# A change to a kernel

A Trainium2 kernel in Tile for eight cores. Each change is traced through the code before it is run; then its result is given, and at the end why.

## The inputs

From the reference program:

~~~python
kernel_name = 'mk_flamingo_gated_d1_seqx_r4_6d0349'
~~~

The reference program's inputs, by name, type and shape, before any split over the cores:

~~~text
x: bfloat16 [4, 512, 256]
ctx_1024: bfloat16 [4, 1024, 256]
g_xattn: bfloat16 [1]
g_ffn: bfloat16 [1]
L0_xattn_Wq: bfloat16 [256, 256]
L0_xattn_bq: bfloat16 [256]
L0_xattn_Wk: bfloat16 [256, 256]
L0_xattn_bk: bfloat16 [256]
L0_xattn_Wv: bfloat16 [256, 256]
L0_xattn_bv: bfloat16 [256]
L0_xattn_Wo: bfloat16 [256, 256]
L0_xattn_bo: bfloat16 [256]
L0_ffn_gate_w: bfloat16 [256, 8]
L0_ffn_gate_b: bfloat16 [8]
L0_ffn_sw1: bfloat16 [1, 256, 512]
L0_ffn_sb1: bfloat16 [1, 512]
L0_ffn_sw2: bfloat16 [1, 256, 256]
L0_ffn_sb2: bfloat16 [1, 256]
L0_ffn_rw1: bfloat16 [8, 256, 512]
L0_ffn_rb1: bfloat16 [8, 512]
L0_ffn_rw2: bfloat16 [8, 256, 256]
L0_ffn_rb2: bfloat16 [8, 256]
~~~

## The kernel

This version passes the check below. Lines that stand in the diff are not repeated here, as marked.

~~~python
import numpy as np
import concourse.bass as bass
from concourse import mybir
from concourse.libnrt import (
    PhysicalAddress,
    get_dma_mask_from_physical,
    logical_to_physical_core_id,
)
BF = mybir.dt.bfloat16
FP = mybir.dt.float32
FR = mybir.dt.float32r
HF = mybir.dt.float16
AF = mybir.ActivationFunctionType
ALU = mybir.AluOpType
P = 128
NE = 9
def input_shard_spec():
    return {
        "x": (("core_a", "core_b"), "hbm", None),
        "ctx_1024": (("core_a", "core_b"), None, None),
    }
def kernel(tc, ins, outs):
    nc = tc.nc
    out = outs[0].rearrange("b s d -> (b s) d")
    with (
        tc.tile_pool(name="const", bufs=1) as cp,
        tc.tile_pool(name="work", bufs=2) as wp,
        tc.tile_pool(name="ptp", bufs=3) as ptp,
        tc.tile_pool(name="ps_s", bufs=2, space=bass.MemoryType.PSUM) as ps_s,
# ... lines 30 to 330 stand in the diff
~~~

## The check

Each version is built for the chip and then run in the instruction-level simulator with its race detector on. The run must end, and the outputs must be finite and agree with the reference within bounds. A version can fail by a data race, a semaphore race, a deadlock, NaN or inf, wrong values, a read of memory that it has not written, or a refusal by the build. The simulator fills memory that was never written with NaN and refuses most reads of bytes that still belong to an earlier tile. Tile gives a tile its slot at its first write; tiles of one tag take their slots in the order in which the code first writes them, while other ready work may be reordered; a deadlock over slots is found when the kernel is built.

## Change 1, to the kernel above

~~~diff
--- before.py
+++ after.py
@@ -30,301 +30,396 @@
         tc.tile_pool(name="ps_o", bufs=1, space=bass.MemoryType.PSUM) as ps_o,
         tc.tile_pool(name="ps_w", bufs=3, space=bass.MemoryType.PSUM) as ps_w,
     ):
-        def bank(shape, dt=FP):
-            return ps_w.tile(shape, dt, tag="w", name="w")
-        x_sb = cp.tile([P, 2, 256], BF, name="x_sb")
-        nc.scalar.dma_start(out=x_sb[:], in_=ins["x"][0].rearrange("(h p) d -> p h d", p=P))
-        rows = cp.tile([40, P], BF, name="rows")
-        nc.scalar.dma_start(out=rows[0:2, :], in_=ins["L0_xattn_bq"].rearrange("(c p) -> c p", p=P))
-        wT = {}
-        ctxT = cp.tile([P, 2, 1024], BF, name="ctxT")
-        def load_wT(n):
-            t = cp.tile([P, 2, 256], BF, name="wT_" + n)
+        with tc.manual_schedule():
+            body(tc, nc, ins, out, cp, wp, ptp, ps_s, ps_o, ps_w)
+def body(tc, nc, ins, out, cp, wp, ptp, ps_s, ps_o, ps_w):
+    def bank(shape, dt=FP):
+        return ps_w.tile(shape, dt, tag="w", name="w")
+    def const(shape, dt, name):
+        return cp.tile(shape, dt, name=name)
+    row = lambda n: ins[n].rearrange("(a b) -> a b", a=1)
+    half = lambda n: ins[n].rearrange("(c p) d -> p c d", p=P)
+    x_sb = const([P, 2, 256], BF, "x_sb")
+    ctx = const([P, 8, 256], BF, "ctx")
+    wn = {n: const([P, 2, 256], BF, "wn_" + n) for n in ("Wk", "Wq", "Wv", "Wo")}
+    xs = ins["x"][0].rearrange("(h p) d -> p h d", p=P)
+    cs = ins["ctx_1024"][0].rearrange("(k p) d -> p k d", p=P)
+    nc.sync.dma_start(out=x_sb[:, 0, :], in_=xs[:, 0, :])
+    nc.scalar.dma_start(out=wn["Wk"][:], in_=half("L0_xattn_Wk"))
+    nc.sync.dma_start(out=ctx[:, 0:2, :], in_=cs[:, 0:2, :])
+    nc.scalar.dma_start(out=wn["Wq"][:], in_=half("L0_xattn_Wq"))
+    nc.sync.dma_start(out=ctx[:, 2:4, :], in_=cs[:, 2:4, :])
+    nc.sync.dma_start(out=ctx[:, 4:8, :], in_=cs[:, 4:8, :])
+    nc.sync.dma_start(out=wn["Wv"][:], in_=half("L0_xattn_Wv"))
+    nc.sync.dma_start(out=x_sb[:, 1, :], in_=xs[:, 1, :])
+    nc.sync.dma_start(out=wn["Wo"][:], in_=half("L0_xattn_Wo"))
+    nc.scalar.preload_act_table(AF.Exp)
+    ident32 = const([P, P], FP, "ident32")
+    ident = const([P, P], BF, "ident")
+    identh = const([P, P], HF, "identh")
+    hm = const([P, 8], FP, "hm")
+    nc.gpsimd.memset(ident32[:], 1.0)
+    nc.gpsimd.affine_select(out=ident32[:], in_=ident32[:], compare_op=ALU.is_equal, fill=0.0, base=0, pattern=[[-1, P]], channel_multiplier=1)
+    brow = const([P, 3, 256], BF, "brow")
+    nc.vector.memset(brow[:], 0.0)
+    nc.gpsimd.dma_start(out=brow[0:1, 0, :], in_=row("L0_xattn_bq"))
+    nc.gpsimd.dma_start(out=brow[0:1, 1, :], in_=row("L0_xattn_bv"))
+    nc.gpsimd.memset(hm[:], 1.0)
+    nc.gpsimd.affine_select(out=hm[:], in_=hm[:], compare_op=ALU.is_ge, fill=0.0, base=0, pattern=[[-16, 8]], channel_multiplier=1)
+    nc.gpsimd.affine_select(out=hm[:], in_=hm[:], compare_op=ALU.is_ge, fill=0.0, base=15, pattern=[[16, 8]], channel_multiplier=-1)
+    mhalf = const([P, 2], FP, "mhalf")
+    nc.vector.memset(mhalf[:], -0.5)
+    ebase = const([P, 8], FP, "ebase")
+    nc.vector.memset(ebase[:], float(np.e))
+    nc.vector.tensor_copy(ident[:], ident32[:])
+    nc.vector.tensor_copy(identh[:], ident32[:])
+    V = const([P, 8, 16, 17], BF, "V")
+    nc.vector.memset(V[:, :, :, 16:17], 1.0)
+    b1_pad = const([P, 512], BF, "b1_pad")
+    b2_pad = const([P, 256], BF, "b2_pad")
+    nc.vector.memset(b1_pad[:], 0.0)
+    nc.vector.memset(b2_pad[:], 0.0)
+    one0 = lambda n: ident[:, 0:1].to_broadcast([P, n])
+    gts = const([P, 2], BF, "gts")
+    gateb = const([P, 8], BF, "gateb")
+    gatew = const([P, 2, 8], BF, "gatew")
+    w1 = const([P, 2, NE, 512], BF, "w1")
+    w2 = const([P, 2, NE, 256], BF, "w2")
+    nc.sync.dma_start(out=brow[0:1, 2, :], in_=row("L0_xattn_bo"))
+    nc.sync.dma_start(out=gts[:, 0:1], in_=row("g_xattn").to_broadcast([P, 1]))
+    nc.sync.dma_start(out=gts[:, 1:2], in_=row("g_ffn").to_broadcast([P, 1]))
+    nc.sync.dma_start(out=gateb[:], in_=row("L0_ffn_gate_b").to_broadcast([P, 8]))
+    nc.sync.dma_start(out=gatew[:], in_=ins["L0_ffn_gate_w"].rearrange("(c p) e -> p c e", p=P))
+    nc.sync.dma_start(out=b1_pad[0:8, :], in_=ins["L0_ffn_rb1"][:, :])
+    nc.sync.dma_start(out=b1_pad[8:9, :], in_=ins["L0_ffn_sb1"][:, :])
+    nc.sync.dma_start(out=b2_pad[0:8, :], in_=ins["L0_ffn_rb2"][:, :])
+    nc.sync.dma_start(out=b2_pad[8:9, :], in_=ins["L0_ffn_sb2"][:, :])
+    for c in range(2):
+        nc.sync.dma_start(out=w1[:, c, 8, :], in_=ins["L0_ffn_sw1"][0][c * P:(c + 1) * P, :])
+    for c in range(2):
+        nc.sync.dma_start(out=w1[:, c, 0:8, :], in_=ins["L0_ffn_rw1"][:, c * P:(c + 1) * P, :].rearrange("e p f -> p e f"))
+    for c in range(2):
+        nc.sync.dma_start(out=w2[:, c, 8, :], in_=ins["L0_ffn_sw2"][0][c * P:(c + 1) * P, :])
+        nc.sync.dma_start(out=w2[:, c, 0:8, :], in_=ins["L0_ffn_rw2"][:, c * P:(c + 1) * P, :].rearrange("e p f -> p e f"))
+    def norm(src, dst):
+        st = wp.tile([P, 6], FP, tag="st", name="st")
+        mv = wp.tile([P, 2], FP, tag="mv", name="mv")
+        ve = wp.tile([P, 1], FP, tag="ve", name="ve")
+        rs = wp.tile([P, 1], FP, tag="rs", name="rs")
+        nc.vector.bn_stats(st[:], src)
+        nc.vector.bn_aggr(mv[:], st[:])
+        nc.vector.tensor_scalar(ve[:], mv[:, 1:2], 1e-5, None, op0=ALU.add)
+        nc.gpsimd.tensor_tensor(rs[:], ve[:], mhalf[:, 0:1], op=ALU.pow)
+        nc.vector.tensor_scalar(dst, src, mv[:, 0:1], rs[:], op0=ALU.subtract, op1=ALU.mult)
+    wT = {n: const([P, 2, 256], BF, "wT_" + n) for n in ("Wk", "Wq", "Wv")}
+    woR = const([P, 2, 256], FR, "woR")
+    ctxT = const([P, 2, 1024], BF, "ctxT")
+    KT = const([P, 2, 1024], BF, "KT")
+    QT = const([P, 2, 2, P], BF, "QT")
+    QX = const([P, 2, 2, 8, P], BF, "QX")
+    xn = const([P, 2, 256], HF, "xn")
+    xnT = const([P, 2, 2, P], HF, "xnT")
+    def t_weight(n, copy):
+        pt = bank([P, 2, 256], BF)
+        for o in range(2):
             for c in range(2):
-                nc.sync.dma_start_transpose(t[:, c, :], ins["L0_xattn_" + n][:, c * P:(c + 1) * P])
-            wT[n] = t
-        load_wT("Wk")
-        for c in range(2):
-            nc.sync.dma_start_transpose(ctxT[:, c, :], ins["ctx_1024"][0][:, c * P:(c + 1) * P])
-        load_wT("Wq")
-        load_wT("Wv")
-        load_wT("Wo")
-        eye = np.eye(P, dtype=np.float32)
-        hmask = (np.arange(P)[:, None] // 16 == np.arange(8)[None, :]).astype(np.float32)
-        ident_d = nc.inline_tensor(eye, name="ident_f32")
-        hm_d = nc.inline_tensor(hmask, name="hmask_f32")
-        ident = cp.tile([P, P], BF, name="ident")
-        nc.gpsimd.dma_start(out=ident[:], in_=ident_d[:, :])
-        ident32 = cp.tile([P, P], FP, name="ident32")
-        nc.gpsimd.dma_start(out=ident32[:], in_=ident_d[:, :])
-        identh = cp.tile([P, P], HF, name="identh")
-        nc.vector.tensor_copy(identh[:], ident[:])
-        hm = cp.tile([P, 8], FP, name="hm")
-        nc.gpsimd.dma_start(out=hm[:], in_=hm_d[:, :])
-        nc.scalar.dma_start(out=rows[2:4, :], in_=ins["L0_xattn_bv"].rearrange("(c p) -> c p", p=P))
-        nc.scalar.dma_start(out=rows[4:36, :], in_=ins["L0_ffn_rb1"].rearrange("e (c p) -> (e c) p", p=P))
-        nc.scalar.dma_start(out=rows[36:40, :], in_=ins["L0_ffn_sb1"].rearrange("e (c p) -> (e c) p", p=P))
-        gts = cp.tile([P, 2], BF, name="gts")
-        nc.gpsimd.dma_start(out=gts[:, 0:1], in_=ins["g_xattn"].rearrange("(a b) -> a b", a=1).to_broadcast([P, 1]))
-        nc.gpsimd.dma_start(out=gts[:, 1:2], in_=ins["g_ffn"].rearrange("(a b) -> a b", a=1).to_broadcast([P, 1]))
-        gateb = cp.tile([P, 8], BF, name="gateb")
-        nc.gpsimd.dma_start(out=gateb[:], in_=ins["L0_ffn_gate_b"].rearrange("(a b) -> a b", a=1).to_broadcast([P, 8]))
-        gatew = cp.tile([P, 2, 8], BF, name="gatew")
-        nc.gpsimd.dma_start(out=gatew[:], in_=ins["L0_ffn_gate_w"].rearrange("(c p) e -> p c e", p=P))
-        bo_pad = cp.tile([P, 256], BF, name="bo_pad")
-        b2_pad = cp.tile([P, 256], BF, name="b2_pad")
-        nc.vector.memset(bo_pad[:], 0.0)
-        nc.vector.memset(b2_pad[:], 0.0)
-        nc.gpsimd.dma_start(out=bo_pad[0:1, :], in_=ins["L0_xattn_bo"].rearrange("(a b) -> a b", a=1))
-        nc.gpsimd.dma_start(out=b2_pad[0:8, :], in_=ins["L0_ffn_rb2"][:, :])
-        nc.gpsimd.dma_start(out=b2_pad[8:9, :], in_=ins["L0_ffn_sb2"][:, :])
-        w1 = cp.tile([P, 2, NE, 512], BF, name="w1")
-        w2 = cp.tile([P, 2, NE, 256], BF, name="w2")
-        for c in range(2):
-            nc.sync.dma_start(out=w1[:, c, 8, :], in_=ins["L0_ffn_sw1"][0][c * P:(c + 1) * P, :])
-        for c in range(2):
-            nc.sync.dma_start(out=w1[:, c, 0:8, :], in_=ins["L0_ffn_rw1"][:, c * P:(c + 1) * P, :].rearrange("e p f -> p e f"))
-        for c in range(2):
-            nc.sync.dma_start(out=w2[:, c, 8, :], in_=ins["L0_ffn_sw2"][0][c * P:(c + 1) * P, :])
-            nc.sync.dma_start(out=w2[:, c, 0:8, :], in_=ins["L0_ffn_rw2"][:, c * P:(c + 1) * P, :].rearrange("e p f -> p e f"))
-        mhalf = cp.tile([P, 2], FP, name="mhalf")
-        nc.vector.memset(mhalf[:], -0.5)
-        V = cp.tile([P, 8, 16, 17], BF, name="V")
-        nc.vector.memset(V[:, :, :, 16:17], 1.0)
-        onesrow = cp.tile([P, P], BF, name="onesrow")
-        nc.vector.memset(onesrow[:], 0.0)
-        nc.vector.memset(onesrow[0:1, :], 1.0)
-        recv = cp.tile([P, 2, 8, 256], BF, name="recv")
+                nc.tensor.transpose(pt[:, c, o * P:(o + 1) * P], wn[n][:, o, c * P:(c + 1) * P], ident[:])
+        copy(wT[n][:] if n in wT else woR[:], pt[:])
+    def t_ctx(k0, k1, copies):
+        n = (k1 - k0) * P
+        for c in range(2):
+            pt = bank([P, n], BF)
+            for k in range(k0, k1):
+                nc.tensor.transpose(pt[:, (k - k0) * P:(k - k0 + 1) * P], ctx[:, k, c * P:(c + 1) * P], ident[:])
+            copies[c](ctxT[:, c, k0 * P:k1 * P], pt[:])
+    def t_x(h):
+        norm(x_sb[:, h, :], xn[:, h, :])
+    def t_x2(h):
+        pt = bank([P, 2, P], HF)
+        for c in range(2):
+            nc.tensor.transpose(pt[:, c, :], xn[:, h, c * P:(c + 1) * P], identh[:])
+        nc.vector.tensor_copy(xnT[:, h, :, :], pt[:])
+    def proj_k(m, k0, k1, copy):
+        n = (k1 - k0) * P
+        pk = bank([P, n])
+        for c in range(2):
+            nc.tensor.matmul(pk[:], lhsT=wT["Wk"][:, c, m * P:(m + 1) * P], rhs=ctxT[:, c, k0 * P:k1 * P], start=c == 0, stop=c == 1)
+        copy(KT[:, m, k0 * P:k1 * P], pk[:])
+    def proj_q(m, hv):
+        pq = bank([P, P])
+        nc.tensor.matmul(pq[:], lhsT=brow[:, 0, m * P:(m + 1) * P], rhs=one0(P), start=True, stop=False)
+        for c in range(2):
+            nc.tensor.matmul(pq[:], lhsT=wT["Wq"][:, c, m * P:(m + 1) * P], rhs=xnT[:, hv, c, :], start=False, stop=c == 1)
+        nc.vector.tensor_copy(QT[:, m, hv, :], pq[:])
+    def expand_q(m, hv, hs, act=()):
+        for h in hs:
+            if h in act:
+                nc.scalar.activation(QX[:, m, hv, h, :], QT[:, m, hv, :], AF.Copy, scale=hm[:, h:h + 1])
+            else:
+                nc.vector.tensor_scalar(QX[:, m, hv, h, :], QT[:, m, hv, :], hm[:, h:h + 1], None, op0=ALU.mult)
+    def proj_v(k2, copy):
+        pv = bank([P, 2, 256])
+        for i in range(2):
+            kt = 2 * k2 + i
+            nc.tensor.matmul(pv[:, i, :], lhsT=one0(P), rhs=brow[:, 1, :], start=True, stop=False)
+            for c in range(2):
+                nc.tensor.matmul(pv[:, i, :], lhsT=ctxT[:, c, kt * P:(kt + 1) * P], rhs=wT["Wv"][:, c, :], start=False, stop=c == 1)
+        copy(
+            V[:, 2 * k2:2 * k2 + 2, :, 0:16].rearrange("p a h d -> p (a h) d"),
+            pv[:].rearrange("p a (h d) -> p (a h) d", d=16))
+    def order(g):
+        hv, r = divmod(g, 16)
+        m, r = divmod(r, 8)
+        ktp, hq = divmod(r, 2)
+        return hv, m, ktp, hq
+    Sb, Pb, Ob = {}, {}, {}
+    def score(g):
+        hv, m, ktp, hq = order(g)
+        S = Sb[g] = ps_s.tile([P, 2, 4, P], FP, tag="S", name="S")
+        for i in range(2):
+            kt = 2 * ktp + i
+            nc.tensor.matmul(S[:, i, :, :], lhsT=KT[:, m, kt * P:(kt + 1) * P], rhs=QX[:, m, hv, 4 * hq:4 * hq + 4, :], start=True, stop=True)
+    def expo(g):
+        Pb[g] = ptp.tile([P, 2, 4, P], BF, tag="pt", name="pt")
+        nc.scalar.activation(Pb[g][:], Sb.pop(g)[:], AF.Exp, scale=0.25)
+    def pv(g):
+        hv, m, ktp, hq = order(g)
+        if g % 16 == 0:
+            Ob[hv] = ps_o.tile([P, 16, 17], FP, tag="O", name="O")
+        O, pt = Ob[hv], Pb.pop(g)
+        for i in range(2):
+            kt = 2 * ktp + i
+            for h in range(4):
+                head = m * 8 + hq * 4 + h
+                first = g % 16 == 0 and i == 0 and h == 0
+                nc.tensor.matmul(O[:, head, :], lhsT=pt[:, i, h, :], rhs=V[:, kt, head, :], start=first, stop=kt == 7, skip_group_check=True)
+    tg = const([P, 2], FP, "tg")
+    D = [dict() for _ in range(2)]
+    dv_copy = nc.vector.tensor_copy
+    ac_copy = nc.scalar.copy
+    def out_a(hv):
+        O = Ob[hv]
+        rc = wp.tile([P, 16], FP, tag="rc", name="rc")
+        nc.vector.reciprocal(rc[:], O[:, :, 16])
+        at = D[hv]["at"] = wp.tile([P, 16, 16], FP, tag="at", name="at")
+        nc.vector.tensor_tensor(at[:], O[:, :, 0:16], rc[:].unsqueeze(2).to_broadcast([P, 16, 16]), op=ALU.mult)
+    def out_b(hv):
+        pa = bank([P, 2, P])
+        for c in range(2):
+            nc.tensor.transpose(pa[:, c, :], D[hv]["at"][:, 8 * c:8 * c + 8, :].rearrange("p h d -> p (h d)"), ident32[:])
+        aT = D[hv]["aT"] = wp.tile([P, 2, P], FR, tag="aT", name="aT")
+        (ac_copy if hv else dv_copy)(aT[:], pa[:])
+    def out_c(hv):
+        po = bank([P, 256])
+        nc.tensor.matmul(po[:], lhsT=one0(P), rhs=brow[:, 2, :], start=True, stop=False)
+        for c in range(2):
+            nc.tensor.matmul(po[:], lhsT=D[hv]["aT"][:, c, :], rhs=woR[:, c, :], start=False, stop=c == 1)
+        x1 = D[hv]["x1"] = wp.tile([P, 256], FP, tag="x1", name="x1")
+        nc.vector.scalar_tensor_tensor(x1[:], po[:], tg[:, 0:1], x_sb[:, hv, :], op0=ALU.mult, op1=ALU.add)
+        xn2 = D[hv]["xn2"] = wp.tile([P, 256], HF, tag="xn2", name="xn2")
+        norm(x1[:], xn2[:])
+    def out_d(hv):
+        px = bank([P, 2, P], HF)
+        for c in range(2):
+            nc.tensor.transpose(px[:, c, :], D[hv]["xn2"][:, c * P:(c + 1) * P], identh[:])
+        xT = D[hv]["xT"] = wp.tile([P, 2, P], HF, tag="xT", name="xT")
+        (ac_copy if hv else dv_copy)(xT[:], px[:])
+    def gate_a(hv):
+        xT = D[hv]["xT"]
+        pg = bank([P, 8])
+        for c in range(2):
+            nc.tensor.matmul(pg[:], lhsT=xT[:, c, :], rhs=gatew[:, c, :], start=c == 0, stop=c == 1)
+        lg = wp.tile([P, 8], FP, tag="lg", name="lg")
+        nc.vector.tensor_tensor(lg[:], pg[:], gateb[:], op=ALU.add)
+        m8 = wp.tile([P, 8], FP, tag="m8", name="m8")
+        nc.vector.max(m8[:], lg[:])
+        ld = wp.tile([P, 8], FP, tag="ld", name="ld")
+        nc.vector.tensor_scalar(ld[:], lg[:], m8[:, 0:1], None, op0=ALU.subtract)
+        ex = wp.tile([P, 8], FP, tag="ex", name="ex")
+        nc.gpsimd.tensor_tensor(ex[:], ebase[:], ld[:], op=ALU.pow)
+        mk = wp.tile([P, 8], FP, tag="mk", name="mk")
+        nc.vector.tensor_scalar(mk[:], lg[:], m8[:, 1:2], None, op0=ALU.is_ge)
+        D[hv].update(ex=ex, mk=mk)
+    def gate_b(hv):
+        ex, mk = D[hv]["ex"], D[hv]["mk"]
+        sm = wp.tile([P, 1], FP, tag="sm", name="sm")
+        nc.vector.tensor_reduce(sm[:], ex[:], axis=mybir.AxisListType.X, op=ALU.add)
+        rm = wp.tile([P, 1], FP, tag="rm", name="rm")
+        nc.vector.reciprocal(rm[:], sm[:])
+        cw = D[hv]["cw"] = wp.tile([P, NE], BF, tag="cw", name="cw")
+        nc.vector.scalar_tensor_tensor(cw[:, 0:8], ex[:], rm[:], mk[:], op0=ALU.mult, op1=ALU.mult)
+        cwB = D[hv]["cwB"] = wp.tile([P, 8, P], BF, tag="cwB", name="cwB")
+        for q in range(2):
+            pb = bank([P, 4, P])
+            for e in range(4):
+                nc.tensor.matmul(pb[:, e, :], lhsT=cw[:, 4 * q + e:4 * q + e + 1].to_broadcast([P, P]), rhs=ident[:], start=True, stop=True)
+            (ac_copy if hv else dv_copy)(cwB[:, 4 * q:4 * q + 4, :], pb[:])
+        pw = bank([NE, P], BF)
+        nc.tensor.transpose(pw[:], cw[:], ident[:])
+        nc.vector.tensor_copy(cwT[hv][0:NE, :], pw[:])
+    cwT = [const([P, P], BF, "cwT%d" % i) for i in range(2)]
+    H = [const([P, NE, 2, P], BF, "H%d" % i) for i in range(2)]
+    yo = [const([P, 256], BF, "yo%d" % i) for i in range(2)]
+    def bias1(ab, e):
+        for f in range(4):
+            nc.tensor.matmul(ab[:, f, :], lhsT=b1_pad[:, f * P:(f + 1) * P], rhs=ident[:, e:e + 1].to_broadcast([P, P]), start=f == 0, stop=False, skip_group_check=True)
+    def up(ab, e, hv):
+        for f in range(4):
+            for c in range(2):
+                nc.tensor.matmul(ab[:, f, :], lhsT=w1[:, c, e, f * P:(f + 1) * P], rhs=D[hv]["xT"][:, c, :], start=False, stop=c == 1, skip_group_check=True)
+    def act(ab, es, hv, silu):
+        n = len(es)
+        sg = wp.tile([P, n, 2, P], BF, tag="sg%d" % n, name="sg")
+        if silu:
+            nc.scalar.activation(sg[:], ab[:, :, 0:2, :], AF.Silu)
+        else:
+            th = wp.tile([P, n, 2, P], BF, tag="th%d" % n, name="th")
+            nc.scalar.activation(th[:], ab[:, :, 0:2, :], AF.Tanh, scale=0.5)
+            nc.gpsimd.tensor_scalar(sg[:], th[:], 0.5, 0.5, op0=ALU.mult, op1=ALU.add)
+        for i, e in enumerate(es):
+            if e < 8:
+                cb = D[hv]["cwB"][:, e:e + 1, :].to_broadcast([P, 2, P])
+                nc.vector.tensor_tensor(sg[:, i], sg[:, i], cb, op=ALU.mult)
+        if not silu:
+            ss = wp.tile([P, n, 2, P], BF, tag="ss%d" % n, name="ss")
+            nc.vector.tensor_tensor(ss[:], ab[:, :, 0:2, :], sg[:], op=ALU.mult)
+            sg = ss
+        e0 = es[0]
+        nc.vector.tensor_tensor(H[hv][:, e0:e0 + n], ab[:, :, 2:4, :], sg[:], op=ALU.mult)
+    def expert(e, hv, silu):
+        ab = bank([P, 1, 4, P])
+        bias1(ab[:, 0], e)
+        up(ab[:, 0], e, hv)
+        act(ab, [e], hv, silu)
+    def down(hv, es, y, last):
+        for e in es:
+            for f in range(2):
+                nc.tensor.matmul(y[:], lhsT=H[hv][:, e, f, :], rhs=w2[:, f, e, :], start=False, stop=last and e == es[-1] and f == 1)
+    def down_start(hv):
+        y = D[hv]["y"] = bank([P, 256])
+        nc.tensor.matmul(y[:], lhsT=cwT[hv][:], rhs=b2_pad[:], start=True, stop=False)
+        return y
+    def finish(hv):
+        nc.vector.scalar_tensor_tensor(yo[hv][:], D[hv]["y"][:], tg[:, 1:2], D[hv]["x1"][:], op0=ALU.mult, op1=ALU.add)
+    t_weight("Wk", ac_copy)
+    t_x(0)
+    t_ctx(0, 2, (ac_copy, dv_copy))
+    t_weight("Wq", ac_copy)
+    proj_k(0, 0, 2, ac_copy)
+    t_x2(0)
+    proj_q(0, 0)
+    expand_q(0, 0, range(4), act=(2, 3))
+    score(0)
+    t_ctx(2, 4, (dv_copy, dv_copy))
+    t_weight("Wv", dv_copy)
+    expand_q(0, 0, range(4, 8))
+    score(1)
+    proj_k(0, 2, 4, dv_copy)
+    proj_v(0, dv_copy)
+    recv = const([P, 2, 8, 256], BF, "recv")
+    fill = {g: [] for g in range(32)}
+    add = lambda g, f, *a, **k: fill[g].append(lambda: f(*a, **k))
+    add(0, t_ctx, 4, 8, (dv_copy, dv_copy))
+    add(1, proj_k, 0, 4, 8, dv_copy)
+    add(1, proj_v, 1, dv_copy)
+    add(2, proj_k, 1, 0, 4, dv_copy)
+    add(3, proj_q, 1, 0)
+    add(3, expand_q, 1, 0, range(4))
+    add(3, proj_v, 2, dv_copy)
+    add(4, expand_q, 1, 0, range(4, 8))
+    add(5, proj_v, 3, dv_copy)
+    add(6, proj_k, 1, 4, 8, dv_copy)
+    add(7, t_x, 1)
+    add(8, t_x2, 1)
+    add(9, proj_q, 0, 1)
+    add(9, expand_q, 0, 1, range(4))
+    add(10, expand_q, 0, 1, range(4, 8))
+    add(11, proj_q, 1, 1)
+    add(11, expand_q, 1, 1, range(4))
+    add(12, expand_q, 1, 1, range(4, 8))
+    add(12, lambda: nc.scalar.activation(tg[:], gts[:], AF.Tanh))
+    add(13, t_weight, "Wo", dv_copy)
+    def late_consts():
         nc.gpsimd.memset(recv[:], 0.0)
-        tg = cp.tile([P, 2], FP, name="tg")
-        nc.scalar.activation(tg[:], gts[:], AF.Tanh)
-        def norm_stats(src, pool, n):
-            st = pool.tile([P, n, 6], FP, tag="st%d" % n, name="st")
-            mv = pool.tile([P, n, 2], FP, tag="mv%d" % n, name="mv")
-            ve = pool.tile([P, n], FP, tag="ve%d" % n, name="ve")
-            rs = pool.tile([P, n], FP, tag="rs%d" % n, name="rs")
-            for i in range(n):
-                nc.vector.bn_stats(st[:, i, :], src[:, i, :])
-                nc.vector.bn_aggr(mv[:, i, :], st[:, i, :])
-            nc.vector.tensor_scalar(ve[:], mv[:, :, 1], 1e-5, None, op0=ALU.add)
-            nc.gpsimd.tensor_tensor(rs[:], ve[:], mhalf[:, 0:n], op=ALU.pow)
-            return mv, rs
-        mv, rs = norm_stats(x_sb, wp, 2)
-        xn = cp.tile([P, 2, 256], HF, name="xn")
-        for i in range(2):
-            nc.vector.tensor_scalar(xn[:, i, :], x_sb[:, i, :], mv[:, i, 0:1], rs[:, i:i + 1], op0=ALU.subtract, op1=ALU.mult)
-        xnT = cp.tile([P, 2, 256], HF, name="xnT")
-        pt = bank([P, 2, 256], HF)
-        for i in range(2):
-            for c in range(2):
-                nc.tensor.transpose(pt[:, c, i * P:(i + 1) * P], xn[:, i, c * P:(c + 1) * P], identh[:])
-        nc.vector.tensor_copy(xnT[:], pt[:])
-        bT = cp.tile([P, 40], FP, name="bT")
-        ptb = bank([P, 40], BF)
-        nc.tensor.transpose(ptb[:], rows[:], ident[0:40, 0:40])
-        nc.vector.tensor_copy(bT[:], ptb[:])
-        b1 = bT[:, 4:40].rearrange("p (e c) -> p e c", c=4)
-        hb1 = cp.tile([P, NE, 4], FP, name="hb1")
-        nc.vector.tensor_scalar(hb1[:], b1, 0.5, None, op0=ALU.mult)
-        KT = cp.tile([P, 2, 1024], BF, name="KT")
-        QT = cp.tile([P, 2, 256], BF, name="QT")
-        QX = cp.tile([P, 2, 2, 8, P], BF, name="QX")
-        def proj_k(m, act):
-            for hh in range(2):
-                pk = bank([P, 512])
-                for c in range(2):
-                    nc.tensor.matmul(pk[:], lhsT=wT["Wk"][:, c, m * P:(m + 1) * P], rhs=ctxT[:, c, hh * 512:(hh + 1) * 512], start=c == 0, stop=c == 1)
-                if act:
-                    nc.scalar.copy(KT[:, m, hh * 512:(hh + 1) * 512], pk[:])
+        for hv in range(2):
+            nc.gpsimd.memset(cwT[hv][:], 0.0)
+            D[hv]["cw"] = None
+    add(8, late_consts)
+    add(15, out_a, 0)
+    add(16, out_b, 0)
+    add(17, out_c, 0)
+    add(19, out_d, 0)
+    add(20, gate_a, 0)
+    add(21, expert, 8, 0, False)
+    add(22, gate_b, 0)
+    for g, e in ((24, 0), (26, 1), (28, 2), (30, 3)):
+        add(g, expert, e, 0, False)
+    for g in range(32):
+        expo(g)
+        if g + 2 < 32:
+            score(g + 2)
+        pv(g)
+        for f in fill[g]:
+            f()
+    nc.scalar.preload_act_table(AF.Silu)
+    out_a(1)
+    expert(4, 0, True)
+    out_b(1)
+    expert(5, 0, True)
+    out_c(1)
+    expert(6, 0, True)
+    expert(7, 0, True)
+    pair = {}
+    for k, es in enumerate(((0, 1), (2, 3))):
+        pair[k] = ps_s.tile([P, 2, 4, P], FP, tag="S", name="ab2")
+        for i, e in enumerate(es):
+            bias1(pair[k][:, i], e)
+    out_d(1)
+    gate_a(1)
+    y0 = down_start(0)
+    ab8 = bank([P, 1, 4, P])
+    bias1(ab8[:, 0], 8)
+    up(ab8[:, 0], 8, 1)
+    act(ab8, [8], 1, True)
+    up(pair[0][:, 0], 0, 1)
+    up(pair[0][:, 1], 1, 1)
+    gate_b(1)
+    act(pair[0], [0, 1], 1, True)
+    up(pair[1][:, 0], 2, 1)
+    up(pair[1][:, 1], 3, 1)
+    act(pair[1], [2, 3], 1, True)
+    down(0, [8, 0, 1, 2, 3, 4, 5, 6, 7], y0, True)
+    finish(0)
+    for k, es in ((2, (4, 5)), (3, (6, 7))):
+        pair[k] = ps_s.tile([P, 2, 4, P], FP, tag="S", name="ab2")
+        for i, e in enumerate(es):
+            bias1(pair[k][:, i], e)
+            up(pair[k][:, i], e, 1)
+        act(pair[k], list(es), 1, True)
+    y1 = down_start(1)
+    down(1, [8, 0, 1, 2, 3, 4, 5, 6, 7], y1, True)
+    finish(1)
+    groups = [list(range(8))]
+    with tc.collective(replica_groups=groups, shared_outs=[recv[:]], sems=2) as cc:
+        for arm in tc.SwitchCoreId([mybir.EngineType.Pool]):
+            rank = arm.logical % 8
+            base = arm.logical - rank
+            root = logical_to_physical_core_id(base, arm.node_id_4)
+            pa = PhysicalAddress.from_phys(root, node_id=arm.node_id_4)
+            if not rank:
+                cc.wait_entry_barrier(synchronizes=[recv[:]])
+            for hv in range(2):
+                if rank:
+                    cc.remote_dma(
+                        recv[:, hv, rank, :], yo[hv][:],
+                        remote_sem=cc.sems[hv], pid=pa.pnc, routing_id=pa.rid,
+                        dma_engine_mask=get_dma_mask_from_physical(int(arm) % 128, root))
                 else:
-                    nc.vector.tensor_copy(KT[:, m, hh * 512:(hh + 1) * 512], pk[:])
-        def proj_q(m):
-            pq = bank([P, 256])
-            for c in range(2):
-                nc.tensor.matmul(pq[:], lhsT=wT["Wq"][:, c, m * P:(m + 1) * P], rhs=xnT[:, c, :], start=c == 0, stop=c == 1)
-            nc.vector.tensor_scalar(QT[:, m, :], pq[:], bT[:, m:m + 1], None, op0=ALU.add)
-        def expand_q(m, hv):
-            for h in range(8):
-                nc.vector.tensor_scalar(QX[:, m, hv, h, :], QT[:, m, hv * P:(hv + 1) * P], hm[:, h:h + 1], None, op0=ALU.mult)
-        def proj_v(k2):
-            pv = bank([P, 2, 256])
-            for i in range(2):
-                kt = 2 * k2 + i
-                for c in range(2):
-                    nc.tensor.matmul(pv[:, i, :], lhsT=ctxT[:, c, kt * P:(kt + 1) * P], rhs=wT["Wv"][:, c, :], start=c == 0, stop=c == 1)
-            nc.vector.tensor_copy(
-                V[:, 2 * k2:2 * k2 + 2, :, 0:16].rearrange("p a h d -> p (a h) d"),
-                pv[:].rearrange("p a (h d) -> p (a h) d", d=16))
-        xb = cp.tile([P, 2, 256], FP, name="xb")
-        woR = cp.tile([P, 2, 256], FR, name="woR")
-        def fold_bias():
-            nc.vector.tensor_copy(woR[:], wT["Wo"][:])
-            bvb = cp.tile([P, 2, P], BF, name="bvb")
-            for c in range(2):
-                nc.vector.tensor_copy(bvb[:, c, :], bT[:, 2 + c:3 + c].to_broadcast([P, P]))
-            pc = bank([P, 256])
-            for c in range(2):
-                nc.tensor.matmul(pc[:], lhsT=bvb[:, c, :], rhs=wT["Wo"][:, c, :], start=c == 0, stop=False)
-            nc.tensor.matmul(pc[:], lhsT=onesrow[:], rhs=bo_pad[:], start=False, stop=True)
-            for i in range(2):
-                nc.vector.scalar_tensor_tensor(xb[:, i, :], pc[:], tg[:, 0:1], x_sb[:, i, :], op0=ALU.mult, op1=ALU.add)
-        def group(hv, m, hq, ktp, O):
-            S = ps_s.tile([P, 2, 4, P], FP, tag="S", name="S")
-            for i in range(2):
-                kt = 2 * ktp + i
-                nc.tensor.matmul(S[:, i, :, :], lhsT=KT[:, m, kt * P:(kt + 1) * P], rhs=QX[:, m, hv, 4 * hq:4 * hq + 4, :], start=True, stop=True)
-            pt_ = ptp.tile([P, 2, 4, P], BF, tag="pt", name="pt")
-            nc.scalar.activation(pt_[:], S[:], AF.Exp, scale=0.25)
-            for i in range(2):
-                kt = 2 * ktp + i
-                for h in range(4):
-                    head = m * 8 + hq * 4 + h
-                    first = m == 0 and hq == 0 and kt == 0 and h == 0
-                    nc.tensor.matmul(O[:, head, :], lhsT=pt_[:, i, h, :], rhs=V[:, kt, head, :], start=first, stop=kt == 7, skip_group_check=True)
-        def attn_out(hv, O):
-            rc = wp.tile([P, 16], FP, tag="rc", name="rc")
-            nc.vector.reciprocal(rc[:], O[:, :, 16])
-            at = wp.tile([P, 16, 16], FP, tag="at", name="at")
-            nc.vector.tensor_tensor(at[:], O[:, :, 0:16], rc[:].unsqueeze(2).to_broadcast([P, 16, 16]), op=ALU.mult)
-            pa = bank([P, 2, P])
-            for c in range(2):
-                nc.tensor.transpose(pa[:, c, :], at[:, 8 * c:8 * c + 8, :].rearrange("p h d -> p (h d)"), ident32[:])
-            aT = wp.tile([P, 2, P], FR, tag="aT", name="aT")
-            nc.vector.tensor_copy(aT[:], pa[:])
-            po = bank([P, 256])
-            for c in range(2):
-                nc.tensor.matmul(po[:], lhsT=aT[:, c, :], rhs=woR[:, c, :], start=c == 0, stop=c == 1)
-            x1 = wp.tile([P, 1, 256], FP, tag="x1", name="x1")
-            nc.vector.scalar_tensor_tensor(x1[:, 0, :], po[:], tg[:, 0:1], xb[:, hv, :], op0=ALU.mult, op1=ALU.add)
-            mv2, rs2 = norm_stats(x1, wp, 1)
-            xn2 = wp.tile([P, 256], HF, tag="xn2", name="xn2")
-            nc.vector.tensor_scalar(xn2[:], x1[:, 0, :], mv2[:, 0, 0:1], rs2[:, 0:1], op0=ALU.subtract, op1=ALU.mult)
-            px = bank([P, 2, P], HF)
-            for c in range(2):
-                nc.tensor.transpose(px[:, c, :], xn2[:, c * P:(c + 1) * P], identh[:])
-            xT = wp.tile([P, 2, P], HF, tag="xT", name="xT")
-            nc.vector.tensor_copy(xT[:], px[:])
-            return x1, xT
-        def gate(xT):
-            pg = bank([P, 8])
-            for c in range(2):
-                nc.tensor.matmul(pg[:], lhsT=xT[:, c, :], rhs=gatew[:, c, :], start=c == 0, stop=c == 1)
-            lg = wp.tile([P, 8], FP, tag="lg", name="lg")
-            nc.vector.tensor_tensor(lg[:], pg[:], gateb[:], op=ALU.add)
-            m8 = wp.tile([P, 8], FP, tag="m8", name="m8")
-            nc.vector.max(m8[:], lg[:])
-            nm = wp.tile([P, 1], FP, tag="nm", name="nm")
-            nc.vector.tensor_scalar(nm[:], m8[:, 0:1], -1.0, None, op0=ALU.mult)
-            ex = wp.tile([P, 8], FP, tag="ex", name="ex")
-            sm = wp.tile([P, 1], FP, tag="sm", name="sm")
-            nc.scalar.activation(ex[:], lg[:], AF.Exp, bias=nm[:], accum_out=sm[:])
-            rm = wp.tile([P, 1], FP, tag="rm", name="rm")
-            nc.vector.reciprocal(rm[:], sm[:])
-            mk = wp.tile([P, 8], FP, tag="mk", name="mk")
-            nc.vector.tensor_scalar(mk[:], lg[:], m8[:, 1:2], rm[:], op0=ALU.is_ge, op1=ALU.mult)
-            cw = wp.tile([P, NE], BF, tag="cw", name="cw")
-            nc.vector.memset(cw[:, 8:9], 1.0)
-            nc.vector.tensor_tensor(cw[:, 0:8], mk[:], ex[:], op=ALU.mult)
-            pb = bank([P, 4, P])
-            pb2 = bank([P, 4, P])
-            cwB = wp.tile([P, 8, P], BF, tag="cwB", name="cwB")
-            for e in range(8):
-                t = pb if e < 4 else pb2
-                nc.tensor.matmul(t[:, e % 4, :], lhsT=cw[:, e:e + 1].to_broadcast([P, P]), rhs=ident[:], start=True, stop=True)
-            nc.vector.tensor_copy(cwB[:, 0:4, :], pb[:])
-            nc.vector.tensor_copy(cwB[:, 4:8, :], pb2[:])
-            cwT = wp.tile([P, P], BF, tag="cwT", name="cwT")
-            nc.vector.memset(cwT[:], 0.0)
-            pw = bank([NE, P], BF)
-            nc.tensor.transpose(pw[:], cw[:], ident[:])
-            nc.vector.tensor_copy(cwT[0:NE, :], pw[:])
-            return cwB, cwT
-        def ffn(hv, x1, xT, cwB, cwT, silu):
-            H = wp.tile([P, NE, 2, P], BF, tag="H", name="H")
-            for e in [8, 0, 1, 2, 3, 4, 5, 6, 7]:
-                ab = bank([P, 4, P])
-                for f in range(4):
-                    for c in range(2):
-                        nc.tensor.matmul(ab[:, f, :], lhsT=w1[:, c, e, f * P:(f + 1) * P], rhs=xT[:, c, :], start=c == 0, stop=c == 1)
-                sg = wp.tile([P, 2, P], BF, tag="sg", name="sg")
-                if silu:
-                    for f in range(2):
-                        nc.scalar.activation(sg[:, f, :], ab[:, f, :], AF.Silu, bias=b1[:, e, f:f + 1])
-                else:
-                    th = wp.tile([P, 2, P], BF, tag="th", name="th")
-                    for f in range(2):
-                        nc.scalar.activation(th[:, f, :], ab[:, f, :], AF.Tanh, bias=hb1[:, e, f:f + 1], scale=0.5)
-                    nc.gpsimd.tensor_scalar(sg[:], th[:], 0.5, 0.5, op0=ALU.mult, op1=ALU.add)
-                if e < 8:
-                    sw = wp.tile([P, 2, P], BF, tag="sw", name="sw")
-                    nc.gpsimd.tensor_tensor(sw[:], sg[:], cwB[:, e:e + 1, :].to_broadcast([P, 2, P]), op=ALU.mult)
-                else:
-                    sw = sg
-                if not silu:
-                    ss = wp.tile([P, 2, P], BF, tag="ss", name="ss")
-                    for f in range(2):
-                        nc.vector.scalar_tensor_tensor(ss[:, f, :], ab[:, f, :], b1[:, e, f:f + 1], sw[:, f, :], op0=ALU.add, op1=ALU.mult)
-                    sw = ss
-                for f in range(2):
-                    nc.vector.scalar_tensor_tensor(H[:, e, f, :], ab[:, 2 + f, :], b1[:, e, 2 + f:3 + f], sw[:, f, :], op0=ALU.add, op1=ALU.mult)
-            y = bank([P, 256])
-            nc.tensor.matmul(y[:], lhsT=cwT[:], rhs=b2_pad[:], start=True, stop=False)
-            for e in [8, 0, 1, 2, 3, 4, 5, 6, 7]:
-                for f in range(2):
-                    nc.tensor.matmul(y[:], lhsT=H[:, e, f, :], rhs=w2[:, f, e, :], start=False, stop=e == 7 and f == 1)
-            yo = cp.tile([P, 256], BF, name="yo%d" % hv)
-            nc.vector.scalar_tensor_tensor(yo[:], y[:], tg[:, 1:2], x1[:, 0, :], op0=ALU.mult, op1=ALU.add)
-            return yo
-        proj_k(0, True)
-        proj_q(0)
-        expand_q(0, 0)
-        state = {}
-        yo = {}
-        for hv in range(2):
-            O = ps_o.tile([P, 16, 17], FP, tag="O", name="O")
-            for m in range(2):
-                for hq in range(2):
-                    for ktp in range(4):
-                        if hv == 0 and m == 0 and hq == 0:
-                            proj_v(ktp)
-                        group(hv, m, hq, ktp, O)
-                        if hv == 0 and m == 0 and hq == 1:
-                            if ktp == 0:
-                                proj_k(1, False)
-                            if ktp == 1:
-                                proj_q(1)
-                            if ktp == 2:
-                                expand_q(1, 0)
-                        if hv == 0 and m == 1 and hq == 0 and ktp < 2:
-                            expand_q(ktp, 1)
-                        if hv == 0 and m == 1 and hq == 1 and ktp == 0:
-                            fold_bias()
-            x1, xT = attn_out(hv, O)
-            cwB, cwT = gate(xT)
-            if hv == 1:
-                nc.scalar.preload_act_table(AF.Silu)
-            yo[hv] = ffn(hv, x1, xT, cwB, cwT, hv == 1)
-        groups = [list(range(8))]
-        with tc.collective(replica_groups=groups, shared_outs=[recv[:]], sems=2) as cc:
-            for arm in tc.SwitchCoreId([mybir.EngineType.Pool]):
-                rank = arm.logical % 8
-                base = arm.logical - rank
-                root = logical_to_physical_core_id(base, arm.node_id_4)
-                pa = PhysicalAddress.from_phys(root, node_id=arm.node_id_4)
-                if not rank:
-                    cc.wait_entry_barrier(synchronizes=[recv[:]])
-                for hv in range(2):
-                    if rank:
-                        cc.remote_dma(
-                            recv[:, hv, rank, :], yo[hv][:],
-                            remote_sem=cc.sems[hv], pid=pa.pnc, routing_id=pa.rid,
-                            dma_engine_mask=get_dma_mask_from_physical(int(arm) % 128, root))
-                    else:
-                        total = sum(
-                            bin(get_dma_mask_from_physical(logical_to_physical_core_id(base + r, arm.node_id_4), root)).count("1")
-                            for r in range(1, 8))
-                        cc.wait_inc(cc.sems[hv], total, acquire=[recv[:]])
-        ov = out.rearrange("(r h p) d -> h p r d", r=8, h=2)
-        for hv in range(2):
-            nc.sync.dma_start(out=ov[hv][:, 0, :], in_=yo[hv][:])
-            nc.sync.dma_start(out=ov[hv][:, 1:8, :], in_=recv[:, hv, 1:8, :])
+                    total = sum(
+                        bin(get_dma_mask_from_physical(logical_to_physical_core_id(base + r, arm.node_id_4), root)).count("1")
+                        for r in range(1, 8))
+                    cc.wait_inc(cc.sems[hv], total, acquire=[recv[:]])
+    ov = out.rearrange("(r h p) d -> h p r d", r=8, h=2)
+    for hv in range(2):
+        nc.sync.dma_start(out=ov[hv][:, 0, :], in_=yo[hv][:])
+        nc.sync.dma_start(out=ov[hv][:, 1:8, :], in_=recv[:, hv, 1:8, :])
~~~

### Trace

1. The diff is one hunk rewriting the body.
 - `with tc.manual_schedule(): body(...)` replaces the inline code; the pools stay.
 - Loads: Wk, Wq, Wv, Wo and ctx arrive untransposed in `wn` and `ctx`. `ident32` and `hm` are built by `memset` and `affine_select`; `brow`, `b1_pad` and `b2_pad` are zero-padded.
 - Attention: `score`, `expo`, `pv` run over g = 0..31 with `fill[g]`; tag S has 2 slots of two banks, O one slot.
 - Tail: `out_a` to `out_d`, `gate_a`, `gate_b`, with `cw`, `cwB`, `cwT`.
 - FFN: `bias1`, `up`, `act`, `down`, `finish`; `ab2` tiles share tag S.
 - The collective and output writes keep their form.

2. Weight layout. `wn[p,o,d]` is W[o·128+p, d]. The transpose of `wn[n][:, o, c*P:(c+1)*P]` lands at `pt[:, c, o*P:(o+1)*P]`, which gives input on partitions and output along the free dimension. That is the layout of the removed transposing DMA. `t_ctx` does the same for ctx. BF transposes write BF PSUM tiles with unit step and even runs, which the Trainium skill's PSUM page permits. Closed.

3. Constants. `hm` keeps p − 16j ≥ 0 and 15 − p + 16j ≥ 0, so p//16 = j. `ident32` keeps p = j. `brow` is zeroed before row 0 of each third is loaded, and `one0` selects row 0, so bias rows are added as intended. Adding bv to V is equivalent to the former fold because softmax weights sum to one. Closed.

4. Does each score find its operands? g = 2 has ktp = 1 and needs KT blocks 2 and 3; `proj_k(0, 2, 4, dv_copy)` precedes the loop. At loop g = 2, score(4) needs blocks 4 and 5; `add(1, proj_k, 0, 4, 8, dv_copy)` is earlier. score(8), issued at g = 6, needs m = 1: fills 2, 3 and 4 supply KT and QX. score(12), at g = 10, follows fill 6. score(16), at g = 14, follows fills 9 and 10; score(24), at g = 22, follows fills 11 and 12. score(31), at g = 29, uses the same completed tensors.

5. V for pv. pv(0) uses kt 0 and 1 from `proj_v(0, dv_copy)`; pv(2) follows fill 1; pv(4) follows fill 3; pv(6) follows fill 5. O has one slot: at g = 16 the new O is first written after `add(15, out_a, 0)` has emitted its readers. `first` is true only at g % 16 == 0, i = 0, h = 0, so the 1088-byte O tile has one bit clear per half. Closed.

6. PSUM space: S is 4 KiB per slot, two slots, four banks; O one bank; "w" three banks. Eight banks, all used, none over.

7. Does `bias1` lose a neighbour's sum? `start=f == 0` clears the bank once; f = 1..3 find clear bits and overwrite; `up` then adds with `start=False`. For a pair, each i is its own 2 KiB bank. Start clears there touch only that bank. `ident[:, e:e+1].to_broadcast` picks row e of `b1_pad`, loaded in rows 0..8. Closed.

8. Does y0 starve tag "w"? `y0 = down_start(0)` holds one slot until `finish(0)`. Then ab8 takes a second and `gate_b(1)` asks for pb, pb, pw. With slots drawn from a free pool, the third slot and ab8's slot serve them, because `act(ab8, [8], 1, True)` is written before `gate_b(1)`. A strict rotation would return to y0's slot at the second pb, ahead of `down(0, ...)` on TensorE, and would lock. The slot policy under `manual_schedule` is not in the printed code; with the free pool it closes. Tag S: pair[0] and pair[1] take both slots, and pair[2] waits only on `act(pair[0], ...)`, already emitted.

9. Gate arithmetic. `ex` is e to the power (lg − max) on GpSimd with SBUF operands only; `sm` is the sum of eight; `mk` is the top-two mask. `scalar_tensor_tensor(cw[:, 0:8], ex[:], rm[:], mk[:], ...)` gives the routed weights. Legal operands.

10. Who writes column 8 of `cw`? The tile is `wp.tile([P, NE], BF, tag="cw", name="cw")` with NE = 9, so columns 0..8. The removed `gate` had `nc.vector.memset(cw[:, 8:9], 1.0)`. In `gate_b` the only write is `cw[:, 0:8]`. `late_consts` writes `recv` and `cwT[hv]`, and only sets the Python entry `D[hv]["cw"] = None`, which `gate_b` replaces with a fresh tile. No other line names `cw` as an output. Column 8 is never written for either half.

11. Is column 8 read? The broadcast matmuls use `cw[:, 4 * q + e:4 * q + e + 1]` with q < 2 and e < 4, so columns 0..7 only. But `nc.tensor.transpose(pw[:], cw[:], ident[:])` reads all nine columns, in fill 22 for hv = 0. Row 8 of `pw` comes from the unwritten bytes. Tag "cw" has two slots and is used twice, so no earlier tile left finite data there: the bytes are the simulator's NaN fill.

12. Where does it go? `nc.vector.tensor_copy(cwT[hv][0:NE, :], pw[:])` places row 8 in `cwT`. `matmul(y[:], lhsT=cwT[hv][:], rhs=b2_pad[:], start=True, ...)` multiplies it with `b2_pad` row 8, the shared expert's sb2. NaN times anything is NaN, so every element of y, then `yo`, then the output is NaN. The zero fill of `cwT` at g = 8 does not help, since the copy overwrites rows 0..8.

13. Remaining places. Expert 8 skips `cb` through `if e < 8`, consistent with weight one, so only the bias row needed column 8. `recv` is zeroed in `late_consts`; `cc.wait_entry_barrier` and the wait count are as before. `yo[hv]` is written by `finish` before the collective.

14. Ranking: the unwritten `cw[:, 8]` is met on every schedule, at the first `gate_b`. The rotation question in step 8 would come earlier, at build, but rests on an unprinted policy. The certain fault is a read of unwritten bytes whose contents are NaN by fill; it should surface as NaN on the way to `yo`, with classification as an unwritten read the near alternative.

Verdict before the run: it produces NaN or inf (chance of passing: 3 in 100).

### Result

The version produced NaN or inf.

~~~text
concourse.bass_interp.WorkerFailure: Worker process crashed during simulation: 1 (exit code 1), 2 (exit code 1), 3 (exit code 1), 4 (exit code 1), 5 (exit code 1), 6 (exit code 1), 7 (exit code 1), 8 (exit code 1)
Worker 1 raised bass_rust.NonfiniteError: w_770 has 128 nan elements, 11.11111111111111%
(The other workers' errors are in this exception's `raised`, and on stderr.)
~~~

## Trying a fix

Steps 10 and 11 found this fault. `w_770` fits the `[NE, P]` tile `pw`: 9 × 128 = 1152 elements, whose row from `cw[:, 8]` holds 128, which is 11.11%. Both halves share `gate_b`, so one write of 1.0 there mends both.

~~~diff
--- before.py
+++ after.py
@@ -248,4 +248,5 @@
         nc.vector.reciprocal(rm[:], sm[:])
         cw = D[hv]["cw"] = wp.tile([P, NE], BF, tag="cw", name="cw")
+        nc.vector.memset(cw[:, 8:9], 1.0)
         nc.vector.scalar_tensor_tensor(cw[:, 0:8], ex[:], rm[:], mk[:], op0=ALU.mult, op1=ALU.mult)
         cwB = D[hv]["cwB"] = wp.tile([P, 8, P], BF, tag="cwB", name="cwB")
~~~

All nine columns of `cw` are now written before the transpose, and row 8 of `cwT` becomes 1.0, which adds `sb2` once per token. The patch adds one Vector write and no tile, so space and slot demand stay the same. The build already passed. What remains is a second fault behind the NaN: the tail of half 1, the collective or the numerical bounds were not reached. Chance of passing: 87 in 100.

The patched version passed the check.

The run confirms that the unwritten column was the only fault the check met: half 1, the collective and the output bounds now pass, in the simulator and not on a chip. The patch cures the fault, since row 8 of `cwT` again carries the weight 1.0 of `sb2`. It gives up no part of the change and adds one small Vector write per half. `gate_a` could hold the tile and its write as well.

## Why change 1 failed

The rule is that every element whose value a later instruction reads and carries on toward the output needs a writer, and memory never written holds the simulator's NaN fill. It comes from the check's description and the missing write in the code. Before the change, `nc.vector.memset(cw[:, 8:9], 1.0)` in `gate` protected the transpose of all nine columns.

On a chip the printed code shows harm, not only a checker's objection: row 8 of `cwT` multiplies `b2_pad` row 8, the shared bias, and must be 1.0, yet holds leftover SBUF bytes. The size of the error is not run, and finite leftovers would do no damage if that bias were zero, which the printed text does not show.

The trace in hindsight. Steps 10 to 12 decided it, and they hold against the code.

The run of the failing version stopped at a `w` tile, so the later spread of NaN to `y` and `yo` in step 12 is not run. Step 8 left open whether slots of tag "w" rotate strictly; that rested on an unprinted policy. The failing version already got past the build, and the patched version keeps the same order of `bank` calls and passes, so that deadlock doubt is closed. No second fault was claimed, and none showed.

To carry over. When a rewrite splits a function and moves its setup, list each partial write of a tile and compare it with the widest later read; here a transpose read nine columns where eight were written.
